# Self-attention group switch: the second group's value weights load through a borrowed feed-forward buffer, and the last two weight splits move later

A Trainium2 kernel in raw Bass, reviewed for correctness before it was run.

## The reference

~~~python
import numpy as np
import jax
import jax.numpy as jnp
def _softmax(x, axis=-1):
    return jax.nn.softmax(x, axis=axis)
def _gelu(x):
    return jax.nn.gelu(x, approximate=True)
def _silu(x):
    return jax.nn.silu(x)
def _sigmoid(x):
    return jax.nn.sigmoid(x)
def _layernorm(x, axis=-1, eps=1e-05):
    m = jnp.mean(x, axis=axis, keepdims=True)
    v = jnp.var(x, axis=axis, keepdims=True)
    return (x - m) / jnp.sqrt(v + eps)
def _scatter_add(tgt, idx, src, axis=0):
    return tgt.at[idx].add(src)
def _segment_sum(src, seg, n):
    return jax.ops.segment_sum(src, seg, n)
kernel_name = 'mk_decoder_postln_d1_seqx_r2_1d0daa'
def setup_inputs(seed: int=0):
    np.random.seed(seed)
    _w = jnp.asarray
    def _rec_inputs():
        import jax
        import jax.numpy as jnp
        _rk = jax.random.key(seed)
        x = -0.0003929 + 0.9999 * jax.random.normal(jax.random.fold_in(_rk, 1), (8, 224, 512), jnp.float32)
        _lenS = 224 - jax.random.randint(jax.random.fold_in(_rk, 7), (8,), 0, max(1, 224 // 4) + 1, jnp.int32)
        _lenS2 = 750 - jax.random.randint(jax.random.fold_in(_rk, 8), (8,), 0, max(1, 750 // 4) + 1, jnp.int32)
        _ctx_768P = jax.random.normal(jax.random.fold_in(_rk, 11), (8, 16, 384), jnp.float32)
        _ctx_768c = jax.random.dirichlet(jax.random.fold_in(_rk, 511), 0.3 * jnp.ones((16,), jnp.float32), (8, 750))
        _ctx_768t = jnp.einsum('bsk,bkd->bsd', _ctx_768c, _ctx_768P)
        _ctx_768t = _ctx_768t * jax.lax.rsqrt(jnp.mean(jnp.square(_ctx_768t)) + 1e-12) * 0.953939
        ctx_768 = 2.09791e-05 + 1.00001 * (_ctx_768t + 0.3 * jax.random.normal(jax.random.fold_in(_rk, 611), (8, 750, 384), jnp.float32))
        return (x, ctx_768)
    x, ctx_768 = _rec_inputs()
    def _L0_attn_setup():
        import jax, jax.numpy as jnp
        import numpy as np
        DIM = 512
        HEADS = 16
        DIM_HEAD = 64
        SOFTCLAMP = 50.0
        def _rmsnorm(x, w):
            eps = jnp.finfo(x.dtype).eps
            var = jnp.mean(jnp.square(x), axis=-1, keepdims=True)
            return x * jax.lax.rsqrt(var + eps) * w
        def _head_rmsnorm(x, gamma):
            norm = jnp.linalg.norm(x, axis=-1, keepdims=True)
            normed = x / jnp.maximum(norm, 1e-12)
            scale = (gamma + 1.0) * DIM_HEAD ** 0.5
            return normed * scale[None, :, None, :]
        key = jax.random.key(seed)
        ks = jax.random.split(key, 7)
        b, n = (4, 1024)
        di = HEADS * DIM_HEAD
        s = 0.02
        return {'tokens': jax.random.normal(ks[0], (b, n, DIM), dtype=jnp.float32), 'norm_w': jnp.ones((DIM,), dtype=jnp.float32), 'Wq': jax.random.normal(ks[1], (DIM, di), dtype=jnp.float32) * s, 'Wkv': jax.random.normal(ks[2], (DIM, 2 * di), dtype=jnp.float32) * s, 'Wo': jax.random.normal(ks[3], (di, DIM), dtype=jnp.float32) * s, 'q_gamma': jnp.zeros((HEADS, DIM_HEAD), dtype=jnp.float32), 'k_gamma': jnp.zeros((HEADS, DIM_HEAD), dtype=jnp.float32)}
    _L0_attn_all = _L0_attn_setup()
    _L0_attn_in = {k: v for k, v in _L0_attn_all.items() if k in ('norm_w', 'Wq', 'Wkv', 'Wo', 'q_gamma', 'k_gamma')}
    del _L0_attn_all
    def _L0_xattn_setup():
        import jax, jax.numpy as jnp
        import numpy as np
        HEADS = 16
        DIM_HEAD = 64
        SCALE = DIM_HEAD ** (-0.5)
        key = jax.random.key(seed)
        ks = jax.random.split(key, 7)
        B, SQ, SKV, QD, CD, ID = (4, 2048, 512, 512, 384, HEADS * DIM_HEAD)
        s = lambda d: 1.0 / np.sqrt(d)
        return {'x': jax.random.normal(ks[0], (B, SQ, QD), jnp.float32), 'context': jax.random.normal(ks[1], (B, SKV, CD), jnp.float32), 'Wq': jax.random.normal(ks[2], (QD, ID), jnp.float32) * s(QD), 'Wk': jax.random.normal(ks[3], (CD, ID), jnp.float32) * s(CD), 'Wv': jax.random.normal(ks[4], (CD, ID), jnp.float32) * s(CD), 'Wo': jax.random.normal(ks[5], (ID, QD), jnp.float32) * s(ID), 'bo': jnp.zeros((QD,), jnp.float32)}
    _L0_xattn_all = _L0_xattn_setup()
    _L0_xattn_in = {k: v for k, v in _L0_xattn_all.items() if k in ('Wq', 'Wk', 'Wv', 'Wo', 'bo')}
    del _L0_xattn_all
    def _L0_ffn_setup():
        import jax, jax.numpy as jnp
        import numpy as np
        HIDDEN = 512
        INNER = 2048
        def _weight_quant(w):
            scale = 1.0 / jnp.clip(jnp.mean(jnp.abs(w)), 1e-05)
            wq = jnp.clip(jnp.round(w * scale), -1.0, 1.0) / scale
            return w + jax.lax.stop_gradient(wq - w)
        def _act_quant(x):
            scale = 127.0 / jnp.clip(jnp.max(jnp.abs(x), axis=-1, keepdims=True), 1e-05)
            xq = jnp.clip(jnp.round(x * scale), -128.0, 127.0) / scale
            return x + jax.lax.stop_gradient(xq - x)
        def _bitlinear(x, w):
            return jnp.einsum('bsi,oi->bso', _act_quant(x), _weight_quant(w))
        key = jax.random.key(seed)
        k0, k1, k2, k3 = jax.random.split(key, 4)
        x = jax.random.normal(k0, (4, 1024, HIDDEN), dtype=jnp.float32)
        w_gate = jax.random.normal(k1, (INNER, HIDDEN), dtype=jnp.float32) / np.sqrt(HIDDEN)
        w_up = jax.random.normal(k2, (INNER, HIDDEN), dtype=jnp.float32) / np.sqrt(HIDDEN)
        w_down = jax.random.normal(k3, (HIDDEN, INNER), dtype=jnp.float32) / np.sqrt(INNER)
        return {'x': x, 'w_gate': w_gate, 'w_up': w_up, 'w_down': w_down}
    _L0_ffn_all = _L0_ffn_setup()
    _L0_ffn_in = {k: v for k, v in _L0_ffn_all.items() if k in ('w_gate', 'w_up', 'w_down')}
    del _L0_ffn_all
    return {'x': x, 'ctx_768': ctx_768, 'L0_attn_norm_w': _L0_attn_in['norm_w'], 'L0_attn_Wq': _L0_attn_in['Wq'], 'L0_attn_Wkv': _L0_attn_in['Wkv'], 'L0_attn_Wo': _L0_attn_in['Wo'], 'L0_attn_q_gamma': _L0_attn_in['q_gamma'], 'L0_attn_k_gamma': _L0_attn_in['k_gamma'], 'L0_xattn_Wq': _L0_xattn_in['Wq'], 'L0_xattn_Wk': _L0_xattn_in['Wk'], 'L0_xattn_Wv': _L0_xattn_in['Wv'], 'L0_xattn_Wo': _L0_xattn_in['Wo'], 'L0_xattn_bo': _L0_xattn_in['bo'], 'L0_ffn_w_gate': _L0_ffn_in['w_gate'], 'L0_ffn_w_up': _L0_ffn_in['w_up'], 'L0_ffn_w_down': _L0_ffn_in['w_down']}
def reference(x, ctx_768, L0_attn_norm_w, L0_attn_Wq, L0_attn_Wkv, L0_attn_Wo, L0_attn_q_gamma, L0_attn_k_gamma, L0_xattn_Wq, L0_xattn_Wk, L0_xattn_Wv, L0_xattn_Wo, L0_xattn_bo, L0_ffn_w_gate, L0_ffn_w_up, L0_ffn_w_down):
    import jax
    import jax.numpy as jnp
    def _L0_attn_ref(tokens, norm_w, Wq, Wkv, Wo, q_gamma, k_gamma):
        import jax, jax.numpy as jnp
        import numpy as np
        DIM = 512
        HEADS = 16
        DIM_HEAD = 64
        SOFTCLAMP = 50.0
        def _rmsnorm(x, w):
            eps = jnp.finfo(x.dtype).eps
            var = jnp.mean(jnp.square(x), axis=-1, keepdims=True)
            return x * jax.lax.rsqrt(var + eps) * w
        def _head_rmsnorm(x, gamma):
            norm = jnp.linalg.norm(x, axis=-1, keepdims=True)
            normed = x / jnp.maximum(norm, 1e-12)
            scale = (gamma + 1.0) * DIM_HEAD ** 0.5
            return normed * scale[None, :, None, :]
        b, n, _ = tokens.shape
        x = _rmsnorm(tokens, norm_w)
        q = x @ Wq
        kv = x @ Wkv
        k, v = jnp.split(kv, 2, axis=-1)
        split = lambda t: t.reshape(b, n, HEADS, DIM_HEAD).transpose(0, 2, 1, 3)
        q, k, v = (split(q), split(k), split(v))
        q = _head_rmsnorm(q, q_gamma)
        k = _head_rmsnorm(k, k_gamma)
        sim = jnp.einsum('bhid,bhjd->bhij', q, k)
        sim = jnp.tanh(sim / SOFTCLAMP) * SOFTCLAMP
        sim = sim * DIM_HEAD ** (-0.5)
        attn = jax.nn.softmax(sim, axis=-1)
        out = jnp.einsum('bhij,bhjd->bhid', attn, v)
        out = out.transpose(0, 2, 1, 3).reshape(b, n, HEADS * DIM_HEAD)
        return out @ Wo
    def _L0_xattn_ref(x, context, Wq, Wk, Wv, Wo, bo):
        import jax, jax.numpy as jnp
        import numpy as np
        HEADS = 16
        DIM_HEAD = 64
        SCALE = DIM_HEAD ** (-0.5)
        b, sq, _ = x.shape
        def split_heads(t):
            return t.reshape(b, -1, HEADS, DIM_HEAD).transpose(0, 2, 1, 3)
        q = split_heads(x @ Wq)
        k = split_heads(context @ Wk)
        v = split_heads(context @ Wv)
        sim = jnp.einsum('bhid,bhjd->bhij', q, k) * SCALE
        attn = jax.nn.softmax(sim, axis=-1)
        out = jnp.einsum('bhij,bhjd->bhid', attn, v)
        out = out.transpose(0, 2, 1, 3).reshape(b, sq, HEADS * DIM_HEAD)
        return out @ Wo + bo
    def _L0_ffn_ref(x, w_gate, w_up, w_down):
        import jax, jax.numpy as jnp
        import numpy as np
        HIDDEN = 512
        INNER = 2048
        def _weight_quant(w):
            scale = 1.0 / jnp.clip(jnp.mean(jnp.abs(w)), 1e-05)
            wq = jnp.clip(jnp.round(w * scale), -1.0, 1.0) / scale
            return w + jax.lax.stop_gradient(wq - w)
        def _act_quant(x):
            scale = 127.0 / jnp.clip(jnp.max(jnp.abs(x), axis=-1, keepdims=True), 1e-05)
            xq = jnp.clip(jnp.round(x * scale), -128.0, 127.0) / scale
            return x + jax.lax.stop_gradient(xq - x)
        def _bitlinear(x, w):
            return jnp.einsum('bsi,oi->bso', _act_quant(x), _weight_quant(w))
        gate = jax.nn.silu(_bitlinear(x, w_gate))
        up = _bitlinear(x, w_up)
        return _bitlinear(gate * up, w_down)
    x = _layernorm(x + _L0_attn_ref(x, L0_attn_norm_w, L0_attn_Wq, L0_attn_Wkv, L0_attn_Wo, L0_attn_q_gamma, L0_attn_k_gamma), axis=-1)
    x = _layernorm(x + _L0_xattn_ref(x, ctx_768, L0_xattn_Wq, L0_xattn_Wk, L0_xattn_Wv, L0_xattn_Wo, L0_xattn_bo), axis=-1)
    x = _layernorm(x + _L0_ffn_ref(x, L0_ffn_w_gate, L0_ffn_w_up, L0_ffn_w_down), axis=-1)
    return x
_drawn_inputs = setup_inputs
def setup_inputs(seed=0):
    import zlib
    import numpy as np
    out = dict(_drawn_inputs(seed))
    spreads = {'L0_attn_norm_w': (1.0, 0.6),
     'L0_attn_q_gamma': (0.0, 0.8),
     'L0_attn_k_gamma': (0.0, 0.8),
     'L0_xattn_bo': (0.0, 0.1)}
    factors = {}
    for name, (base, spread) in spreads.items():
        noise = np.random.default_rng([zlib.crc32(name.encode()), seed]).standard_normal(out[name].shape)
        drawn = base * np.exp(spread * noise) if base else spread * noise
        out[name] = jnp.asarray(drawn.astype(out[name].dtype))
    for name, factor in factors.items():
        out[name] = (out[name] * factor).astype(out[name].dtype)
    return out
~~~

## The kernel before

This version passed the check below.

Parts that the change does not touch are left out, as marked.

~~~python
import math
from collections import namedtuple
from contextlib import ExitStack
import concourse.bass as bass
from concourse import mybir
ALU = mybir.AluOpType
ACT = mybir.ActivationFunctionType
AX = mybir.AxisListType
F32 = mybir.dt.float32
F32R = mybir.dt.float32r
I32 = mybir.dt.int32
BF16 = mybir.dt.bfloat16
P = 128
BANK = 512
HALF = 64
GROUPS = 2
RMS_EPS = 1.1920929e-07
LN_EPS = 1e-5
SOFTCLAMP = 50.0
RSQRT_GUESS = float(0x5F3759DF)
RSQRT_LINKS = 11
ROUND = 1.5 * 2.0 ** 23
# ... lines 23 to 28 left out
class Chain:
# ... lines 30 to 41 left out
    def end(self):
        assert self.n == self.per, (self.n, self.per)
def counter(b, g, steps, ahead=0):
    return lambda per, k: b * per + ((g * steps + ahead) * per + k)
class Batch:
# ... lines 47 to 54 left out
class Map:
    def __init__(self, nc, stage, at):
        self.nc, self.stage, self.at = nc, stage, at
    def __call__(self, name, shape, dt=F32):
# ... lines 59 to 68 left out
def self_attention(nc, ctx, at, psum, shared, x, norm_w, Wq, Wkv, Wo, q_gamma, k_gamma, acc, x1, ff_weights, ff_sum, ff_mean, ff_scale):
    B, N, DM = x.shape
    H, D = q_gamma.shape
    HG = H // GROUPS
    NP = HG // 2
    GC = HG * D
    KC = DM // P
    R = N // 2
    VP = 3 * D
    NB = 4
    AHEAD = 2
    LINKS = 1 + RSQRT_LINKS
    LN_LINKS = 3 + RSQRT_LINKS
    NW = len(ff_weights)
    ff_flat = [flat(w) for w in ff_weights]
    WN = ff_flat[0].shape[1]
    WC = WN // B
# ... lines 86 to 89 left out
    def sem(name):
        return ctx.enter_context(nc.semaphore("sa_" + name))
# ... lines 92 to 94 left out
    HN = 2 * HG + 2
# ... lines 96 to 146 left out
    UNITS = """XT0 XT1 Q0 K0 Q1 K1 V0 T0 V1 T1 T2 T3""".split()
# ... lines 148 to 152 left out
    X_ROWS = {"XT0": slice(0, HALF), "XT1": slice(HALF, R)}
# ... lines 154 to 204 left out
    LAST_USES = ["Q1", "K1", "V1"]
    assert [u for u in UNITS if u in LAST_USES] == LAST_USES
    def weights_after(order):
        return {name: i for i, name in enumerate([name for name, n in order if name in LAST_USES])}
    def looped(g):
        return B - AHEAD
    def batches_of(b, g):
        if not isinstance(b, int):
            return [(g, counter(b, g, B, n)) for n in range(AHEAD + 1)]
        there = [0 <= g * B + b + n < GROUPS * B for n in range(AHEAD + 1)]
        return [((g * B + b + n) // B, counter(b, g, B, n)) if there[n] else None for n in range(AHEAD + 1)]
    def last_of_group(b, g, n):
        return isinstance(b, int) and (g * B + b + n) % B == B - 1 and (g * B + b + n) // B + 1 < GROUPS
    def filled_count(u, at):
        return at(plan.uses[slot[u]], plan.nth[u] + 1)
    def drained_count(u, at):
        return at(plan.uses[slot[u]], plan.nth[u] + 2)
    def free_count(u, at):
        return at(plan.uses[slot[u]], plan.nth[u] + 1)
    def step_before(u, at):
        return at(plan.uses[slot[u]], 1)
    def sync(sp):
        sp.dma_start(wnorm[:, :], norm_w.rearrange("(k p) -> p k", p=P), allow_slow_non_contiguous=True).then_inc(consts, 16)
        for t, gamma in enumerate((q_gamma, k_gamma)):
            sp.dma_start(gam[:, t, :], gamma.rearrange("(p t) d -> (t d) p", t=2),
                         allow_slow_non_contiguous=True).then_inc(consts, 16)
        def load_weights(g, which):
            c0 = g * GC
            blocks = [Wq[:, c0:c0 + GC], Wkv[:, c0:c0 + GC], Wkv[:, H * D + c0:H * D + c0 + GC], Wo[c0:c0 + GC, :]]
            for i in which:
                n = 4 * g + i
                if n >= 2:
                    sp.wait_ge(w_done, n - 1)
                sp.dma_start(stage[:, n % 2], blocks[i].rearrange("(k p) n -> p k n", p=P)).then_inc(w_in[n % 2], 16)
        def load_rows(src, before):
            if before:
                sp.wait_ge(filled[slot["XT1"]], filled_count("XT1", before))
                sp.wait_ge(ss_done, before(2, 2))
            sp.dma_start(xin[:, :, :], src.rearrange("(c r) n -> r c n", r=R)).then_inc(x_in, 16)
        def row(t, b):
            return t[bass.ds(b, 1)].rearrange("o s n -> (o s) n")
        def load_feed_forward(b, before):
            if before:
                sp.wait_ge(ff_added, before(NW, NW))
            for m in range(NW):
                sp.dma_start(ff_in[:, m, :], ff_flat[m][:, bass.ds(b * WC + (WC if before else 0), WC)]).then_inc(ff_loaded[m], 16)
        load_rows(x[0], None)
        load_weights(0, range(2))
# ... lines 253 to 258 left out
        def store(g, b):
            at = counter(b, g, B)
            if g:
                sp.wait_ge(y_done, counter(b, 0, B)(2, 2))
            else:
                sp.wait_ge(drained[slot["Y1"]], drained_count("Y1", at))
            dst = x1 if g else acc
            sp.dma_start(dst[b].rearrange("(c r) n -> r c n", r=R), y[:, :, :]).then_inc(stored, 16)
        for g in range(GROUPS):
            with sp.Fori(0, B - AHEAD - 1) as b:
                load_rows(row(x, b + AHEAD + 1), counter(b, g, B, AHEAD))
                if g == 0:
                    load_feed_forward(b, counter(b, g, B))
                store(g, b)
            for b in range(B - AHEAD - 1, B if g + 1 < GROUPS else B - 2):
                if g + 1 < GROUPS:
                    if b == B - 2:
                        load_weights(g + 1, range(2, 4))
                    load_rows(x[b + AHEAD + 1 - B], counter(b, g, B, AHEAD))
                if g == 0 and b + 1 < B:
                    load_feed_forward(b, counter(b, g, B))
                store(g, b)
        def last_stores():
            store(GROUPS - 1, B - 1)
            sp.wait_ge(stored, 16 * (GROUPS * B + 1))
        return lambda: store(GROUPS - 1, B - 2), last_stores
    def gpsimd(pool):
        make_identity(pool, ident, made)
        pool.memset(zero[:, :], 0.0).then_inc(made, 1)
        pool.memset(ones[:, :], 1.0).then_inc(made, 1)
        pool.wait_ge(made, 4)
        for t, value in ((v_hi, 1.0), (v_lo, 0.0)):
            pool.memset(t[:, :, :, D:2 * D].bitcast(F32), value).then_inc(pads, 1)
        ORDER = steps("""P1 P2 P3 B0 P4 P5 P6 P7 B1 B2 B3 P0+""")
        def split_weights(h, at):
            pool.wait_ge(p_hi_done, at(HG, h + 1))
            pool.tensor_tensor(p_lo[:, h % NB, :], pr[:, h % NB, :], f32(p_hi[:, h % NB, :]), ALU.subtract).then_inc(p_split, 1)
        def split_output(p, at):
            pool.wait_ge(drained[slot[f"O{p}"]], drained_count(f"O{p}", at))
            if p == 0:
                pool.wait_ge(drained[slot["Y1"]], step_before("Y1", at))
            pool.tensor_tensor(o_hi[:, p, :], o32[:, p % 2, :], zero[:, 0:1].to_broadcast([P, N]), ALU.add).then_inc(o_hi_done, 1)
            pool.wait_ge(o_hi_done, at(NP, p + 1))
            pool.tensor_tensor(o_lo[:, p, :], o32[:, p % 2, :], f32(o_hi[:, p, :]), ALU.subtract).then_inc(o_split, 1)
        def do(name, at):
            if name[0] == "P":
# ... lines 305 to 320 left out
    def tensor(pe):
# ... lines 322 to 401 left out
        ORDER = steps("""S1 O0 O1 S2 Q0+ O2 O3 K0+ S3 O4 O5 Q1+ O6 O7 K1+ V0+ Y0 T0+ V1+ S0+ T1+ T2+ Y1 T3+ X++""")
        PROJECTED = [u for u in UNITS if u[0] != "X"]
        WEIGHTS_FOR = {next(u for u in PROJECTED if u[0] == kind): i + 1 for i, kind in enumerate("QKV")}
# ... lines 405 to 417 left out
        def step(b, g):
            batches = batches_of(b, g)
            for name, n in ORDER:
                if batches[n]:
                    if name in WEIGHTS_FOR and isinstance(b, int) and (b + n) % B == 0:
                        pe.wait_ge(w_done, 4 * batches[n][0] + WEIGHTS_FOR[name])
                    elif name == "Y0":
                        pe.wait_ge(w_done, 4 * batches[n][0] + 4)
                    do(name, batches[n][1])
        for b in range(-AHEAD, 0):
# ... lines 428 to 433 left out
        def add_totals():
            pe.wait_ge(made, 4)
            pe.wait_ge(ff_summed, 1)
            pe.wait_ge(*drained_last("P2"))
            pe.matmul(bank["P2"][:, 0:NW], ones[:, :], ff_sum[:, :], start=True, stop=True).then_inc(ff_total, 1)
        def last(name):
            if name == "total":
                add_totals()
            else:
                if name == "Y0":
                    pe.wait_ge(w_done, 4 * GROUPS)
                do(name, counter(B - 1, GROUPS - 1, B))
        return last
    def scalar(act):
# ... lines 448 to 455 left out
        def transposed_qk(g, u, at):
            p = int(u[1])
            act.wait_ge(filled[slot[u]], filled_count(u, at))
            act.activation(q_hi[:, p, :], ps(u)[:, 0:N], ACT.Copy).then_inc(t_hi_done, 1)
            act.activation(k_hi[:, p, :], ps(u)[:, N:2 * N], ACT.Copy, scale=gam[:, 1, g * NP + p:g * NP + p + 1]).then_inc(t_hi_done, 1)
        def clamp(h, at):
            u = f"S{h}"
            act.wait_ge(filled[slot[u]], filled_count(u, at))
            act.activation(th[:, h % NB, :], ps(u)[0:R, 0:2 * N], ACT.Tanh, scale=1.0 / SOFTCLAMP).then_inc(drained[slot[u]], 1)
        def exponentials(h, at):
            act.wait_ge(drained[slot[f"S{h}"]], drained_count(f"S{h}", at))
            act.activation(pr[:, h % NB, :], th[:, h % NB, :], ACT.Exp, scale=SOFTCLAMP * float(D) ** -0.5).then_inc(p_done, 1)
        def weights_hi(h, at):
            act.wait_ge(p_done, at(HG, h + 1))
            act.activation(p_hi[:, h % NB, :], pr[:, h % NB, :], ACT.Copy).then_inc(p_hi_done, 1)
        def weight_sums(p, at):
            u = f"O{p}"
            act.wait_ge(filled[slot[u]], filled_count(u, at))
            if p >= 2:
                act.wait_ge(drained[slot[f"O{p - 2}"]], drained_count(f"O{p - 2}", at))
            act.activation(sums[0:HALF, p % 2, :], ps(u)[HALF:P, 0:N], ACT.Copy).then_inc(sums_done, 1)
            act.activation(sums[HALF:P, p % 2, :], ps(u)[0:HALF, N:2 * N], ACT.Copy).then_inc(sums_done, 1)
        def split_weights(n):
            i = n % 4
            act.wait_ge(w_in[n % 2], 16 * (n // 2 + 1))
            if i == 0:
                act.wait_ge(consts, 16 * 3)
            for k in range(KC):
                scale = 1.0 if i == 3 else wnorm[:, k:k + 1]
                act.activation(w_hi[i][:, k, :], stage[:, n % 2, k, :], ACT.Copy, scale=scale).then_inc(w_hi_done, 1)
        def transposed_x(u, at):
            act.wait_ge(filled[slot[u]], filled_count(u, at))
            act.activation(x_columns(xt_hi, u), x_blocks(u), ACT.Copy).then_inc(xt_hi_done, 1)
        def values_hi(c, at):
            u = f"V{c}"
            act.wait_ge(filled[slot[u]], filled_count(u, at))
            act.wait_ge(norm_own[0], at(LINKS, LINKS))
            act.activation(pair_view(v_hi, c), ps(u)[0:R, :].rearrange("r (p t d) -> r p t d", t=2, d=D),
                           ACT.Copy, scale=rq[:, 0, 2 * HG + c:2 * HG + c + 1]).then_inc(v_hi_done, 1)
        def add_magnitudes(m, b):
            act.wait_ge(ff_loaded[m], counter(b, 0, B)(16, 16))
            act.activation(ff_in[:, m, :], ff_in[:, m, :], ACT.Abs,
                           accum_out=ff_part[:, m, bass.ds(b, 1)]).then_inc(ff_added, 1)
        def load_residual(g, b, at):
            act.wait_ge(drained[slot["Y1"]], step_before("Y1", at))
            if g:
                act.wait_ge(stored, counter(b, 0, B)(16, 32))
            src = acc if g else x
            act.dma_start(res[:, :, :], src[b].rearrange("(c r) n -> r c n", r=R)).then_inc(res_in, 16)
        ORDER = steps("""A2 A3 E2 E3 P2 B0 A4 P3 W0 Q0+ E4 A5 P4 E5 W1 B1 P5 K0+ A6 A7 E6 E7 P6 B2 P7 W2 Q1+ B3 L K1+ V0+ T0+ X++ V1+
                   A0+ A1+ T1+ T2+ E0+ P0+ E1+ P1+ T3+ XT0++ XT1++""")
        WEIGHTS_AFTER = weights_after(ORDER)
# ... lines 508 to 523 left out
        def step(b, g):
            batches = batches_of(b, g)
            for name, n in ORDER:
                if batches[n]:
                    if isinstance(b, int) and g * B + b + n == 0:
                        if name == "Q0":
                            split_weights(0)
                            split_weights(1)
                        elif name == "Q1":
                            split_weights(2)
                        elif name == "T0":
                            act.wait_ge(gam_ready, 2)
                    do(name, batches[n][0], b, batches[n][1])
                    if name == "T3" and isinstance(b, int) and g * B + b + n == 0:
                        split_weights(3)
                    if name in WEIGHTS_AFTER and last_of_group(b, g, n):
                        split_weights(4 * (g + 1) + WEIGHTS_AFTER[name])
        for b in range(-AHEAD, 0):
            step(b, 0)
        for g in range(GROUPS):
            with act.Fori(0, looped(g)) as b:
                step(b, g)
            for b in range(looped(g), B if g + 1 < GROUPS else B - 1):
                step(b, g)
            if g + 1 < GROUPS:
                act.wait_ge(filled[slot["Y1"]], counter(B - 1, g, B)(plan.uses[slot["Y1"]], plan.nth["Y1"] + 1))
                split_weights(4 * (g + 1) + 3)
        return lambda name: do(name, GROUPS - 1, B - 1, counter(B - 1, GROUPS - 1, B))
    def vector(dve):
        ROWS = slice(2 * HG, 2 * HG + 2)
        def mean_squares(at):
            dve.wait_ge(ss_done, at(2, 2))
            dve.tensor_scalar(guard[:, :], ss[:, :], 1e-24 / DM, 1e-24 * RMS_EPS, ALU.mult, ALU.add).then_inc(rows_done, 1)
            dve.tensor_scalar(ssq[:, 0, ROWS], ss[:, :], 1.0 / DM, RMS_EPS, ALU.mult, ALU.add).then_inc(rows_done, 1)
        def head_norms(u, at):
            i, c = "QK".index(u[0]), int(u[1])
            dve.wait_ge(sq_done, at(4, SQUARED.index(u) + 1))
            dve.tensor_reduce(ssq[:, c, i * HG:i * HG + HG], sq[:, 2 * c + i, :].rearrange("r (h d) -> r h d", d=D),
                              AX.X, ALU.add).then_inc(reduced[c], 1)
# ... lines 563 to 589 left out
        def transposed_qk(g, u, at):
# ... lines 591 to 593 left out
            dve.scalar_tensor_tensor(k_lo[:, p, :], ps(u)[:, N:2 * N], gam[:, 1, g * NP + p:g * NP + p + 1], f32(k_hi[:, p, :]),
                                     ALU.mult, ALU.subtract).then_inc(drained[slot[u]], 1)
        def invert_sums(p, at):
            dve.wait_ge(sums_done, at(2 * NP, 2 * p + 2))
# ... lines 598 to 613 left out
        def layernorm_link(link, b):
# ... lines 615 to 617 left out
            if link == 0:
                for c in range(2):
                    dve.wait_ge(drained[slot[f"Y{c}"]], drained_count(f"Y{c}", counter(b, 1, B)))
                dve.bn_stats(stats[:, 0, :], y[:, 0, :])
                dve.bn_stats(stats[:, 1, :], y[:, 1, :]).then_inc(ln_own, 1)
# ... lines 623 to 630 left out
            else:
                for c in range(2):
                    dve.tensor_scalar(y[:, c, :], y[:, c, :], mv[:, c, 0:1], rs[:, c:c + 1], ALU.subtract, ALU.mult).then_inc(y_done, 1)
        for used in drained.values():
            dve.sem_inc(used, 1)
        dve.sem_inc(stored, 16)
        dve.wait_ge(consts, 16 * 3)
        dve.tensor_scalar(gam[:, :, :], gam[:, :, :], 1.0, float(D) ** 0.5, ALU.add, ALU.mult).then_inc(gam_ready, 1)
        dve.wait_ge(gam_ready, 1)
        dve.tensor_tensor(gam[:, 1, :], gam[:, 0, :], gam[:, 1, :], ALU.mult).then_inc(gam_ready, 1)
        dve.wait_ge(gam_ready, 2)
        def weights_lo(n):
            i = n % 4
            for k in range(KC):
                dve.wait_ge(w_hi_done, KC * n + k + 1)
                scale = 1.0 if i == 3 else wnorm[:, k:k + 1]
                lo = dve.scalar_tensor_tensor(w_lo[i][:, k, :], stage[:, n % 2, k, :], scale, f32(w_hi[i][:, k, :]), ALU.mult, ALU.subtract)
            lo.then_inc(w_done, 1)
        def transposed_x(u, at):
            t = int(u[2])
            dve.wait_ge(xt_hi_done, at(2, t + 1))
            dve.tensor_tensor(x_columns(xt_lo, u), x_blocks(u), f32(x_columns(xt_hi, u)), ALU.subtract).then_inc(drained[slot[u]], 1)
        def values_lo(c, at):
            u = f"V{c}"
            dve.wait_ge(v_hi_done, at(2, c + 1))
            rows = ps(u)[0:R, :].rearrange("r (p t d) -> r p t d", t=2, d=D)
            for t in range(2):
                at_v = slice(2 * D * t, 2 * D * t + D)
                lo = dve.scalar_tensor_tensor(v_lo[:, c, :, at_v], rows[:, :, t, :], rq[:, 0, 2 * HG + c:2 * HG + c + 1],
                                              f32(v_hi[:, c, :, at_v]), ALU.mult, ALU.subtract)
            lo.then_inc(drained[slot[u]], 1)
        ORDER = steps("""HK0+ D1 N0.0+ N0.1+ N0.2+ N0.3+ N0.4+ N0.5+ N0.6+ N0.7+ N0.8+ N0.9+ N0.10+ I2 N0.11+ Q0+ K0+ D2 I3 HQ1+ D3
                   HK1+ N1.0+ N1.1+ N1.2+ N1.3+ N1.4+ N1.5+ N1.6+ N1.7+ N1.8+ N1.9+ N1.10+ N1.11+ Q1a+ K1a+ Q1b+ K1b+ T0+ V0+ Y0
                   V1+ T1+ T2+ G++ Y1 F0 T3+ XT0++ XT1++ F1 F2 F3 F4 F5 F6 F7 F8 F9 F10 I0+ D0+ F11 F12 HQ0++ F13 F14 I1+""")
        WEIGHTS_AFTER = {"T0": 0, "V0": 1, "V1": 2}
        SQUARED = ["Q0", "K0", "Q1", "K1"]
        def do(name, g, b, at):
            if name == "G":
                mean_squares(at)
            elif name[0] == "F":
                if g:
                    layernorm_link(int(name[1:]), b)
            elif name[0] == "X":
                transposed_x(name, at)
            elif name[0] == "T":
                transposed_qk(g, name, at)
            elif name[0] == "H":
# ... lines 678 to 684 left out
        def step(b, g):
            batches = batches_of(b, g)
            for name, n in ORDER:
                if batches[n] and not (isinstance(b, int) and g * B + b + n == GROUPS * B - 1 and name[0] in "ID") and not (
                        isinstance(b, int) and g * B + b == GROUPS * B - 2 and name[0] == "F"):
                    if isinstance(b, int) and g * B + b + n == 0:
                        if name == "HQ0":
                            weights_lo(0)
                            weights_lo(1)
                        elif name == "HQ1":
                            weights_lo(2)
                    do(name, batches[n][0], b, batches[n][1])
                    if name == "T3" and isinstance(b, int) and g * B + b + n == 0:
                        weights_lo(3)
                    if name == "Y1" and last_of_group(b, g, n):
                        weights_lo(4 * (g + 1) + 3)
                    if name in WEIGHTS_AFTER and last_of_group(b, g, n):
                        weights_lo(4 * (g + 1) + WEIGHTS_AFTER[name])
        for b in range(-AHEAD, 0):
            step(b, 0)
        for g in range(GROUPS):
            with dve.Fori(0, looped(g)) as b:
                step(b, g)
            for b in range(looped(g), B if g + 1 < GROUPS else B - 1):
                step(b, g)
            if g == 0:
                dve.wait_ge(ff_added, NW * B)
                dve.tensor_reduce(ff_sum[:, :], ff_part[:, :, :], AX.X, ALU.add).then_inc(ff_summed, 1)
        def mean_magnitudes():
            dve.wait_ge(ff_total, 1)
            dve.tensor_scalar(ff_mean[:, :], bank["P2"][:, 0:NW], 1.0 / (P * WN), 1e-5, ALU.mult, ALU.max).then_inc(ff_meaned, 1)
            dve.wait_ge(ff_meaned, 1)
            dve.reciprocal(ff_scale[:, :], ff_mean[:, :]).then_inc(ff_scaled, 1)
        def last(name):
            if name == "total":
                mean_magnitudes()
            elif name[0] == "E":
                layernorm_link(int(name[1:]), B - 2)
            else:
# ... lines 724 to 734 left out
def cross_attention(nc, ctx_mem, mem, psum, shared, sa_free, sa_projected, sa_stage_free, ff_scaled, x1, ctx, Wq, Wk, Wv, Wo, bo, acc, x2, ff_held, ff_weights, ff_ternary, ff_scale):
    B, N, DM = x1.shape
    _, S, CD = ctx.shape
    H = Wq.shape[1] // HALF
    D = HALF
    HG = H // GROUPS
    NP = HG // 2
    GC = HG * D
    KC, CC = DM // P, CD // P
    R = N // 2
    J = 126
    JC = -(-S // J)
    J0 = [min(J * j, S - J) for j in range(JC)]
    JL = S - J * (JC - 1)
    JN = [J] * (JC - 2) + [JL, J]
    JH = JC // 2
    SH = S // 2 + 1
    S1 = S - SH
    SK = S // 2
    VH = HG // 2
    VC = VH * D
    assert GC == BANK and R <= P and SH <= BANK and JC == 6 and SH % 2 == 0 and S % 2 == 0 and HG == 8 and KC == 4 and CC == 3
    NW = len(ff_weights)
    ff_flat = [flat(w) for w in ff_weights]
    to_flat = [flat(w) for w in ff_ternary]
    WN = ff_flat[0].shape[1]
    WB = B - 2
    WC = -(-WN // (GROUPS * WB) // 16) * 16
    ff_at = [min(WC * s, WN - WC) for s in range(GROUPS * WB)]
    PB = 3
    def steps(order):
        return [(name.rstrip("+"), name.endswith("+")) for name in order.split()]
    def sem(name):
        return ctx_mem.enter_context(nc.semaphore("ca_" + name))
# ... lines 769 to 793 left out
    xt_kept = nc.dram_tensor("xt_kept", [B, P, 2, KC, N], F32, kind="Internal").ap()
    ct_kept = nc.dram_tensor("ct_kept", [B, P, 2, CC, S], F32, kind="Internal").ap()
# ... lines 796 to 823 left out
    CACHED = ("XT", "CT")
    ROWS = {"a": slice(0, HALF), "b": slice(HALF, R)}
    TURN = ("P0", "P1", "T", "O")
    FRONT = steps("""S1 CT00+ XT0+ O0 O1 S2 O2 S3 O3 O4 O5 O6 XT1+ O7 total CT01+ CT02+ CT10+ Y0 CT11+ CT12+ Y1 Q0+ K00+ K01+
                     K10+ S0.0+ K11+ Q1+ K20+ S0.1+ K21+ Q2+ T0.0+ S1.0+ T1.0+ Q3+ V00+ V01+ V02+ V03+ T0.1+ S1.1+ T1.1+ V04+
                     V05+ ~+ K30+ O0+ V10+ O1+ K31+ V11+ T2.0+ S2.0+ T3.0+ V12+ V13+ V14+ V15+""")
    CROSS_FRONT = [token for token in FRONT if token[1]]
    ORDERS = [steps("""XT0+ XT1+ T2.1 S2.1 T3.1 Q0+ Q1+ CT00+ O2 CT01+ CT02+ O3 CT10+ CT11+ V00+ CT12+ Q2+ T4.0 S3.0 T5.0 V01+
# ... lines 832 to 840 left out
    LAST = steps("""V13 T2.1 T3.1 S2.1 O2 O3 T4.0 S3.0 T5.0 V14 V15 T4.1 S3.1 T5.1 O4 T6.0 O5 x! ~ T7.0 u0! T6.1 T7.1 u1! O6
                    O7 u2! y! u3! Y0 Y1""")
    WORK = [(2 * p + odd, k) for p in range(NP) for k in range(2) for odd in range(2)]
# ... lines 844 to 857 left out
    UNITS = [kind_of(order, "XCQKV") for order in ORDERS]
    FRONT_UNITS = kind_of(CROSS_FRONT, "XCQKV")
    assert sorted(FRONT_UNITS) == sorted(UNITS[0]) and sorted(UNITS[1]) == sorted(u for u in UNITS[0] if u[0:2] not in CACHED)
    LATE = kind_of(LAST, "V")
    assert sorted(UNITS[2] + LATE) == sorted(UNITS[1]) and all(u[0:2] == "V1" for u in LATE)
    front_plan, plans, last_plan = banks(CROSS_FRONT, TURN[0:2], "T0.0"), [banks(order) for order in ORDERS], banks(LAST)
    LOOPS = [B - 1, B - 1, 1]
    def uses(plan, s):
        return plan.uses.get(s, 0)
    def uses_before(plan, s):
        n = B * GROUPS * HG if s in ("SA", "SB") else 0
        for earlier, times in ((front_plan, 1), *zip(plans, LOOPS)):
# ... lines 870 to 875 left out
    class Step:
        def __init__(self, plan, count):
            self.plan, self.count = plan, count
        def __call__(self, u):
# ... lines 880 to 942 left out
    ff_chunk = ff_chunk[:, 0:WC]
    def looped(g):
        return B - 1 - g
    def after(b, g):
        return None if g + 1 == GROUPS and b == B - 1 else batch(b, g, 1)
    def scores_count(h, c, at, drains=0):
        return at(HG, 2 * (h // 2) + c + 1) + drains
    def nth(h, k):
        return WORK.index((h, k)) + 1
    def weights_view(h, c, x, lo):
        rows = ROWS[x]
        return big[0:J, h % 2, :, int(lo), c * R + rows.start:c * R + rows.stop]
    def blocks_view(bank, x):
        width = ROWS[x].stop - ROWS[x].start
        return bank[0:J, 0:JC * width].rearrange("s (j r) -> s j r", r=width)
    def v_view(vh, j, lo):
        v = v_st[:, j, :, :]
        first, step = (D, D) if lo else (0, 3 * D)
# ... lines 961 to 969 left out
    FRONT_USE, FIRST_USE = first_uses(FRONT_UNITS), first_uses(UNITS[1])
    CHUNKS = [[(i, k) for i in [*first, 3] for k in range(blocks_k[i])] for first in (sorted(FRONT_USE, key=FRONT_USE.get), (0, 1, 2))]
    W = len(CHUNKS[0])
    WP = W - blocks_k[3]
    assert WP % 2 == 0 and W % 2 == 0
    SPLIT_AT_SWITCH = {B - 2: {"K20": [0], "V05": [1], "V10": [2], "K21": [3], "V13": [4], "V14": [5], "V15": [6]},
# ... lines 976 to 979 left out
    EARLY = range(2, 8)
    def waiting(n):
        if n >= W and n % W in EARLY:
            at = n % W - EARLY.start
# ... lines 984 to 989 left out
    def sync(sp):
        def load_weights(g, first, last):
            c0 = g * GC
            blocks = [Wq[:, c0:c0 + GC], Wk[:, c0:c0 + GC], Wv[:, c0:c0 + GC], Wo[c0:c0 + GC, :]]
            for at, (i, k) in enumerate(CHUNKS[g][first:last], first):
                n = g * W + at
                if g and at in EARLY:
                    sp.dma_start(waiting(n), blocks[i][k * P:k * P + P, :]).then_inc(spare_in, 16)
                    continue
                if n >= WP + 2:
                    sp.wait_ge(w_done, n - 7 if g and at in (EARLY.stop, EARLY.stop + 1) else n - 1)
                sp.dma_start(stage[:, n % 2, :], blocks[i][k * P:k * P + P, :]).then_inc(w_in[n % 2], 16)
        def load_x(src, before):
            if before:
# ... lines 1004 to 1011 left out
        HALVES = (slice(0, JH * J), slice(JH * J, S))
# ... lines 1013 to 1025 left out
        def store(g, b):
            if g:
                sp.wait_ge(y_done, counter(b, 0, B)(2, 2))
            else:
                summed = step_of(b, g)("Y1")
# ... lines 1031 to 1043 left out
        def load_feed_forward(s, m):
            if m == 0 and s % WB == 0:
                sp.wait_ge(w_done, W * (s // WB + 1))
            if s or m:
                sp.wait_ge(ff_out, 16 * (NW * s + m))
            sp.dma_start(ff_chunk, ff_flat[m][:, ff_at[s]:ff_at[s] + WC]).then_inc(ff_in, 16)
        def store_feed_forward(s, m):
            sp.wait_ge(ff_done, NW * s + m + 1)
            sp.dma_start(to_flat[m][:, ff_at[s]:ff_at[s] + WC], ff_small).then_inc(ff_out, 16)
        def hold(m, done, also=None):
# ... lines 1054 to 1058 left out
        def rest(ff_first, ff_second, ff_third, ff_fourth):
# ... lines 1060 to 1067 left out
            for g in range(GROUPS):
                for b in range(B):
# ... lines 1070 to 1074 left out
                    elif b == WB and g + 1 < GROUPS:
                        sp.wait_ge(ff_out, 16 * NW * WB)
                        load_weights(g + 1, 0, 2)
                    elif b == B - 1 and g + 1 < GROUPS:
                        load_weights(g + 1, 8, 10)
                    elif b == B - 2 and g + 1 == GROUPS:
                        sp.wait_ge(ff_out, 16 * NW * WB * GROUPS)
                        hold(0, step_of(b, g)("Q3"), ff_first)
                        hold(1, step_of(b, g)("K31"))
# ... lines 1084 to 1117 left out
    def gpsimd(pool):
        def normalise(h, c, at):
            pool.wait_ge(rec_done, at(2 * HG, nth(h, c)))
            w = pr[:, h % PB, c, :]
            pool.tensor_tensor(w, w, rec[:, h % PB, c:c + 1].to_broadcast([R, S]), ALU.mult).then_inc(norm_done, 1)
        def split_output(p, at, st):
# ... lines 1124 to 1128 left out
            pool.wait_ge(o_hi_done, at(NP, p + 1))
            pool.tensor_tensor(o_lo[:, p, :], o32[:, p % 2, :], f32(o_hi[:, p, :]), ALU.subtract).then_inc(o_split, 1)
        ORDERS = [steps("""N4.1 N5.1 FR0 B1 FC0 N6.0 N7.0 FT0 N6.1 N7.1 A FR1 B2 FC1 N0.0+ N1.0+ FT1 KX N0.1+ N1.1+ FR2 B3 FC2
                           N2.0+ N3.0+ FT2 N2.1+ N3.1+ L B0+ N4.0+ N5.0+ KC"""),
# ... lines 1133 to 1136 left out
        def add_bias(b):
            pool.wait_ge(res_in, counter(b, 0, B)(16, 16))
            v = bias[:, :]
            pool.tensor_tensor(res[:, :, :], res[:, :, :], bass.AP(bias, v.offset, [v.ap[0], (0, 2), (1, DM)]), ALU.add).then_inc(bias_added, 1)
        rs_chain = Chain(pool, rs_own, 3 * 4)
        def refine_rsqrt(b):
            rs_chain.step(counter(b, 0, B))
            pool.wait_ge(guess_done, counter(b, 0, B)(1, 1))
            pool.sem_inc(rs_begun, 1)
            for n in range(3):
# ... lines 1147 to 1153 left out
        def round_weights(m, at):
            pool.wait_ge(ff_in, at(16 * NW, 16 * (m + 1)))
            pool.sem_inc(ff_turns, 1)
            pool.tensor_scalar(ff_chunk, ff_chunk, ff_scale[:, m:m + 1], ROUND, ALU.mult, ALU.add).then_inc(ff_rounded, 1)
        def clip_weights(m, at):
            pool.wait_ge(ff_rounded, at(NW, m + 1))
            pool.sem_inc(ff_turns, 1)
            pool.tensor_scalar(ff_chunk, ff_chunk, ROUND - 1.0, ROUND + 1.0, ALU.max, ALU.min).then_inc(ff_clipped, 1)
        def ternary_weights(m, at):
            pool.wait_ge(ff_clipped, at(NW, m + 1))
            pool.sem_inc(ff_turns, 1)
            pool.tensor_scalar(ff_small, ff_chunk, -ROUND, None, ALU.add).then_inc(ff_done, 1)
# ... lines 1166 to 1215 left out
    def tensor(pe):
# ... lines 1217 to 1293 left out
        def transpose_weights(h, c, at, st):
            tiles = [(st(f"T{h}.{c}{x}"), rows) for x, rows in ROWS.items()]
            for to, _ in tiles:
                pe.wait_ge(to.free, to.nth_free)
            pe.wait_ge(norm_done, at(2 * HG, nth(h, c)))
            pe.sem_inc(t_begun, 1)
            for j in range(JC):
# ... lines 1301 to 1337 left out
        def step(g, b, at, ahead, weights=0):
            st = step_of(b, g)
            for name, next_batch in ORDERS[order_of(b, g)]:
                if next_batch and weights and name in weights_for(g + 1):
                    pe.wait_ge(w_done, weights + weights_for(g + 1)[name])
                if name == "Y0":
                    pe.wait_ge(w_done, W * (g + 1))
                do(name, ahead if next_batch else at, st)
        def first(name):
            for sa_done in sa_free(name):
                pe.wait_ge(*sa_done)
            if name in weights_for(0):
                pe.wait_ge(w_done, weights_for(0)[name])
            do(name, at_front, at_front_step)
        def front(last):
# ... lines 1353 to 1369 left out
    def scalar(act):
        def split_weights(g, which):
            for n in which:
                n += g * W
# ... lines 1374 to 1378 left out
                elif n >= W and n % W in EARLY:
                    act.wait_ge(spare_in, 16 * len(EARLY))
                    source = waiting(n)
                else:
                    act.wait_ge(w_in[n % 2], 16 * (loads_before(n) + 1))
                    source = waiting(n)
                act.activation(w_hi[i][:, k, :], source, ACT.Copy, scale=scale).then_inc(w_hi_done, 1)
        def kept(u, at):
            if u == "XT0":
# ... lines 1388 to 1390 left out
        def hi_of(u, at, st):
# ... lines 1392 to 1394 left out
            if u[0] == "X":
                t = int(u[2])
                act.activation(xt_hi[:, 2 * t:2 * t + 2, :], st(u).bank[:, 0:2 * N].rearrange("p (k n) -> p k n", k=2),
                               ACT.Copy).then_inc(xt_hi_done, 1)
            elif u[0] == "C":
                j0, j1 = keys_of(u)
                act.activation(ct_hi[:, int(u[3]), j0:j1], st(u).bank[:, 0:j1 - j0], ACT.Copy).then_inc(ct_hi_done, 1)
            elif u[0] == "Q":
                act.activation(q_hi[:, int(u[1]), :], st(u).bank[:, 0:N], ACT.Copy).then_inc(q_hi_done, 1)
            elif u[0] == "K":
                p, a = int(u[1]), int(u[2])
# ... lines 1406 to 1425 left out
        ORDERS = [steps("""XT0+ XT1+ T2.1a T2.1b T3.1a T3.1b S4.1 Q0+ S5.1 Q1+ CT00+ O2 CT01+ CT02+ O3 CT10+ CT11+ V00+ CT12+
# ... lines 1427 to 1475 left out
    def vector(dve):
# ... lines 1477 to 1567 left out
        ORDERS = [steps("""XT0+ XT1+ T2.1a T2.1b M4.1 M5.1 T3.1a T3.1b R4.1 Q0+ R5.1 Q1+ CT00+ O2 CT01+ CT02+ O3 CT10+ CT11+
# ... lines 1569 to 1663 left out
def feed_forward(nc, ctx, at, psum, ident, ca_free, held, x2, F, wt, wmean, out):
    M, DM = x2.shape
    KC, FC, FB = DM // P, F // P, F // BANK
    T = M // P
    OC = DM // P
    assert M % P == 0 and DM == BANK and FB == 4 and KC == 4
    def sem(name):
        return ctx.enter_context(nc.semaphore("ff_" + name))
# ... lines 1672 to 1915 left out
    def vector(dve):
        for used in (xq_done, y_summed):
            dve.sem_inc(used, 1)
        X = 5
        LN = 4
        H = 2 + 2
        FIRST = H + 3 * X
# ... lines 1923 to 2059 left out
def layers(nc, base, held, x, ctx_768, norm_w, Wq, Wkv, Wo, q_gamma, k_gamma, xWq, xWk, xWv, xWo, bo, acc1, x1, acc2, x2, weights,
           ternary, total, mean, scale, out):
    EARLY = 66208
    with ExitStack() as ctx:
        start = -(-nc.sbuf_base // 32) * 32
        ctx.enter_context(nc.sbuf_tensor("arena", [P, nc.sbuf_top - nc.sbuf_base - 64], mybir.dt.uint8))
# ... lines 2066 to 2070 left out
        psum = {s: ctx.enter_context(nc.psum_tensor(f"att_ps_{s}", [P, 2 * BANK], F32)) for s in ("SA", "SB")}
        psum.update({s: ctx.enter_context(nc.psum_tensor(f"att_ps_{s}", [P, BANK], F32)) for s in ("T", "O", "P0", "P1")})
# ... lines 2073 to 2136 left out
def decoder_layer(nc, x, ctx_768, norm_w, Wq, Wkv, Wo, q_gamma, k_gamma, xWq, xWk, xWv, xWo, bo, w_gate, w_up, w_down, out):
    def rows(name):
        return nc.dram_tensor(name, x.shape, F32, kind="Internal").ap()
    acc1, x1, acc2, x2 = rows("acc1"), rows("x1"), rows("acc2"), rows("x2")
    weights = [w_gate, w_up, w_down]
    ternary = [nc.dram_tensor(f"ternary{m}", w.shape, BF16, kind="Internal").ap() for m, w in enumerate(weights)]
    size = 2 * sum(w.shape[0] // P * w.shape[1] for w in weights)
    with ExitStack() as ctx:
        def per_weight(name):
            return ctx.enter_context(nc.sbuf_tensor("ff_" + name, [P, len(weights)], F32))
        total, mean, scale = per_weight("total"), per_weight("mean"), per_weight("scale")
        ctx.enter_context(nc.sbuf_tensor("at_held", [P, size], mybir.dt.uint8))
# ... lines 2149 to 2155 left out
_INS = ["x", "ctx_768", "L0_attn_norm_w", "L0_attn_Wq", "L0_attn_Wkv", "L0_attn_Wo", "L0_attn_q_gamma", "L0_attn_k_gamma",
        "L0_xattn_Wq", "L0_xattn_Wk", "L0_xattn_Wv", "L0_xattn_Wo", "L0_xattn_bo", "L0_ffn_w_gate", "L0_ffn_w_up", "L0_ffn_w_down"]
def kernel(**inputs):
# ... lines 2159 to 2164 left out
    for name in _INS:
        a = _np.ascontiguousarray(inputs[name])
        arrays[f"in_{name}_dram"] = a
        args.append(nc.dram_tensor(f"in_{name}_dram", a.shape, _mybir.dt.from_np(a.dtype), kind="ExternalInput").ap())
    shape = inputs["x"].shape
    args.append(nc.dram_tensor("out_dram", shape, _mybir.dt.float32, kind="ExternalOutput").ap())
# ... lines 2171 to 2174 left out
~~~

## The change

At the switch from head group 0 to group 1, the value weights (n = 6) no longer queue for a `stage` slot. They load into the first 2048 columns of `ff_in`, which is idle between two chunks of feed-forward weights. SP can therefore start that load as soon as ScalarE has summed chunk 6, and chunk 7 waits until the weights have been split. The low half of the value weights moves behind `XT1`. ScalarE's half of the split of the output weights (n = 7) moves inside its first step of group 1, and VectorE's low half moves behind its last step of group 0, so that ScalarE and VectorE stall less at the switch.

~~~diff
--- before.py
+++ after.py
@@ -220,8 +220,12 @@
     def drained_count(u, at):
         return at(plan.uses[slot[u]], plan.nth[u] + 2)
     def free_count(u, at):
         return at(plan.uses[slot[u]], plan.nth[u] + 1)
+    SPARE = 6
+    spare = ff_in[:, :, :].rearrange("p m n -> p (m n)")[:, 0:KC * GC].rearrange("p (k n) -> p k n", n=GC)
+    def waiting(n):
+        return spare if n == SPARE else stage[:, n % 2]
     def step_before(u, at):
         return at(plan.uses[slot[u]], 1)
     def sync(sp):
         sp.dma_start(wnorm[:, :], norm_w.rearrange("(k p) -> p k", p=P), allow_slow_non_contiguous=True).then_inc(consts, 16)
@@ -232,11 +236,13 @@
             c0 = g * GC
             blocks = [Wq[:, c0:c0 + GC], Wkv[:, c0:c0 + GC], Wkv[:, H * D + c0:H * D + c0 + GC], Wo[c0:c0 + GC, :]]
             for i in which:
                 n = 4 * g + i
-                if n >= 2:
+                if n == SPARE:
+                    sp.wait_ge(ff_added, NW * (B - 1))
+                elif n >= 2:
                     sp.wait_ge(w_done, n - 1)
-                sp.dma_start(stage[:, n % 2], blocks[i].rearrange("(k p) n -> p k n", p=P)).then_inc(w_in[n % 2], 16)
+                sp.dma_start(waiting(n), blocks[i].rearrange("(k p) n -> p k n", p=P)).then_inc(w_in[n % 2], 16)
         def load_rows(src, before):
             if before:
                 sp.wait_ge(filled[slot["XT1"]], filled_count("XT1", before))
                 sp.wait_ge(ss_done, before(2, 2))
@@ -275,8 +281,10 @@
                     if b == B - 2:
                         load_weights(g + 1, range(2, 4))
                     load_rows(x[b + AHEAD + 1 - B], counter(b, g, B, AHEAD))
                 if g == 0 and b + 1 < B:
+                    if b == B - 2:
+                        sp.wait_ge(w_done, SPARE + 1)
                     load_feed_forward(b, counter(b, g, B))
                 store(g, b)
         def last_stores():
             store(GROUPS - 1, B - 1)
@@ -481,9 +489,9 @@
             if i == 0:
                 act.wait_ge(consts, 16 * 3)
             for k in range(KC):
                 scale = 1.0 if i == 3 else wnorm[:, k:k + 1]
-                act.activation(w_hi[i][:, k, :], stage[:, n % 2, k, :], ACT.Copy, scale=scale).then_inc(w_hi_done, 1)
+                act.activation(w_hi[i][:, k, :], waiting(n)[:, k, :], ACT.Copy, scale=scale).then_inc(w_hi_done, 1)
         def transposed_x(u, at):
             act.wait_ge(filled[slot[u]], filled_count(u, at))
             act.activation(x_columns(xt_hi, u), x_blocks(u), ACT.Copy).then_inc(xt_hi_done, 1)
         def values_hi(c, at):
@@ -535,20 +543,22 @@
                             act.wait_ge(gam_ready, 2)
                     do(name, batches[n][0], b, batches[n][1])
                     if name == "T3" and isinstance(b, int) and g * B + b + n == 0:
                         split_weights(3)
+                    if name == "W0" and isinstance(b, int) and b == 0 and g:
+                        act.wait_ge(filled[slot["Y1"]], counter(B - 1, g - 1, B)(plan.uses[slot["Y1"]], plan.nth["Y1"] + 1))
+                        split_weights(4 * g + 3)
                     if name in WEIGHTS_AFTER and last_of_group(b, g, n):
                         split_weights(4 * (g + 1) + WEIGHTS_AFTER[name])
         for b in range(-AHEAD, 0):
             step(b, 0)
         for g in range(GROUPS):
-            with act.Fori(0, looped(g)) as b:
+            if g:
+                step(0, g)
+            with act.Fori(1 if g else 0, looped(g)) as b:
                 step(b, g)
             for b in range(looped(g), B if g + 1 < GROUPS else B - 1):
                 step(b, g)
-            if g + 1 < GROUPS:
-                act.wait_ge(filled[slot["Y1"]], counter(B - 1, g, B)(plan.uses[slot["Y1"]], plan.nth["Y1"] + 1))
-                split_weights(4 * (g + 1) + 3)
         return lambda name: do(name, GROUPS - 1, B - 1, counter(B - 1, GROUPS - 1, B))
     def vector(dve):
         ROWS = slice(2 * HG, 2 * HG + 2)
         def mean_squares(at):
@@ -643,9 +653,9 @@
             i = n % 4
             for k in range(KC):
                 dve.wait_ge(w_hi_done, KC * n + k + 1)
                 scale = 1.0 if i == 3 else wnorm[:, k:k + 1]
-                lo = dve.scalar_tensor_tensor(w_lo[i][:, k, :], stage[:, n % 2, k, :], scale, f32(w_hi[i][:, k, :]), ALU.mult, ALU.subtract)
+                lo = dve.scalar_tensor_tensor(w_lo[i][:, k, :], waiting(n)[:, k, :], scale, f32(w_hi[i][:, k, :]), ALU.mult, ALU.subtract)
             lo.then_inc(w_done, 1)
         def transposed_x(u, at):
             t = int(u[2])
             dve.wait_ge(xt_hi_done, at(2, t + 1))
@@ -661,9 +671,9 @@
             lo.then_inc(drained[slot[u]], 1)
         ORDER = steps("""HK0+ D1 N0.0+ N0.1+ N0.2+ N0.3+ N0.4+ N0.5+ N0.6+ N0.7+ N0.8+ N0.9+ N0.10+ I2 N0.11+ Q0+ K0+ D2 I3 HQ1+ D3
                    HK1+ N1.0+ N1.1+ N1.2+ N1.3+ N1.4+ N1.5+ N1.6+ N1.7+ N1.8+ N1.9+ N1.10+ N1.11+ Q1a+ K1a+ Q1b+ K1b+ T0+ V0+ Y0
                    V1+ T1+ T2+ G++ Y1 F0 T3+ XT0++ XT1++ F1 F2 F3 F4 F5 F6 F7 F8 F9 F10 I0+ D0+ F11 F12 HQ0++ F13 F14 I1+""")
-        WEIGHTS_AFTER = {"T0": 0, "V0": 1, "V1": 2}
+        WEIGHTS_AFTER = {"T0": 0, "V0": 1}
         SQUARED = ["Q0", "K0", "Q1", "K1"]
         def do(name, g, b, at):
             if name == "G":
                 mean_squares(at)
@@ -695,10 +705,10 @@
                             weights_lo(2)
                     do(name, batches[n][0], b, batches[n][1])
                     if name == "T3" and isinstance(b, int) and g * B + b + n == 0:
                         weights_lo(3)
-                    if name == "Y1" and last_of_group(b, g, n):
-                        weights_lo(4 * (g + 1) + 3)
+                    if name == "XT1" and last_of_group(b, g, 1):
+                        weights_lo(4 * (g + 1) + 2)
                     if name in WEIGHTS_AFTER and last_of_group(b, g, n):
                         weights_lo(4 * (g + 1) + WEIGHTS_AFTER[name])
         for b in range(-AHEAD, 0):
             step(b, 0)
@@ -707,8 +717,9 @@
                 step(b, g)
             for b in range(looped(g), B if g + 1 < GROUPS else B - 1):
                 step(b, g)
             if g == 0:
+                weights_lo(4 * (g + 1) + 3)
                 dve.wait_ge(ff_added, NW * B)
                 dve.tensor_reduce(ff_sum[:, :], ff_part[:, :, :], AX.X, ALU.add).then_inc(ff_summed, 1)
         def mean_magnitudes():
             dve.wait_ge(ff_total, 1)
~~~

## The check

The check is the build for the chip, then a run in the instruction-level simulator with its race detector on. The run must end, and the outputs must be finite and agree with the reference within bounds. The ways it can end:

A. it passes
B. a data race: two accesses to the same memory (SBUF, PSUM or DRAM) that nothing orders, a PSUM bank conflict among them
C. a semaphore race: a wait that different increments can meet, or an increment or clear that is not ordered with a wait and can change what the wait sees
D. deadlock or hang: instructions wait on each other for ever, whether the build finds the cycle, the simulator stops, or the run times out
E. NaN or inf turns up in an output or on the way
F. wrong values: finite, but they differ from the reference by more than the check allows
G. a read of memory that was never written or still holds another tile's data, or an access out of bounds
H. the build refuses the kernel: no space, an operand or instruction that the hardware rules do not allow, or a check of the builder such as low-precision accumulation
I. the chip stops the program with an error

## The review, before the run

Constants: B = 8, GROUPS = 2, AHEAD = 2, NW = 3, KC = 4, GC = 512, WC = 1024. Loads n = 4..7 are group 1's Q, K, V and output weights.

**Shape of `spare`.** `ff_in` has 3 × 1024 floats per partition and `spare` takes 2048 of them, viewed as [128, 4, 512]. This fits, and both are float32.

**Data in `spare`.**
- Chunk 6 is read and rewritten by `add_magnitudes` at step 6. The n = 6 load waits for `ff_added` ≥ 21 = 3 × 7, so those accesses are finished.
- ScalarE reads `spare` after `w_in[0]` ≥ 64, which is the sum of all four loads on that semaphore. VectorE reads it behind `w_hi_done`.
- Chunk 7 overwrites it after `sp.wait_ge(w_done, SPARE + 1)`, which is `weights_lo(6)`.

These accesses are ordered.

**`stage[1]`.** Load n = 7 still waits for `w_done` ≥ 6, so `weights_lo(5)` has read the slot. Safe.

**`w_hi` and `w_lo`.**
- Index 2 is rewritten after `V1+` of batch 7 has filled, and PE's first V0 of group 1 waits for `w_done` ≥ 7.
- Index 3 is rewritten after the same `filled[slot["Y1"]]` count as before, and Y0 of group 1 waits for 8.
- VectorE still produces `w_done` in the order 4, 5, 6, 7, and ScalarE produces `w_hi_done` in the same order.

**Deadlock.**
- `weights_lo(6)` follows XT1 in VectorE's step 6. That needs ScalarE's XT1, which comes after `split_weights(6)`.
- ScalarE's W0 in step 7 needs chunk 7, which needs only `weights_lo(6)` from step 6.
- `weights_lo(7)` follows VectorE's I1+ of step 7. That needs ScalarE's B1 of step (0, 1), which comes after W0 and the new `split_weights(7)`. The split needs only load 7 and a Y1 already filled.

No cycle was found.

**Loop peeling.** ScalarE runs `step(0, 1)` and then `Fori(1, 6)`. Batches 0..6 of group 1 each run once, and the counters use the true b. Group 1 has no `last_of_group`. Safe.

**Semaphore `w_in[0]`, the place that deserves the least trust.** Loads 0, 2, 4 and 6 each add 16. ScalarE waits for 16, 32, 48 and 64 through `act.wait_ge(w_in[n % 2], 16 * (n // 2 + 1))`.

Before the change, load 6 waited for `w_done` ≥ 5. That implies `weights_lo(4)`, hence `split_weights(4)`, hence that ScalarE had passed its wait for 48. Load 4's increments were thus known to have landed before load 6 was issued.

Now load 6 waits only for `ff_added` ≥ 21. ScalarE gives that at W2 of step 6. Its order reads `P7 W2 Q1+ B3 L K1+`, and `split_weights(4)`, with the wait for 48, comes after Q1+ of the same step. So the new condition is met before that wait has run.

No earlier SP wait stands behind ScalarE's wait for 48 either. Load 4 can only come from SP's prologue, because the loop issues only `range(2, 4)`. The `filled`, `ss_done`, `drained` and `ff_added` waits do not depend on ScalarE having passed its wait for 48.

Loads 4 and 6 are therefore two DMAs on one semaphore, and SP issues load 6 without that wait for 48 behind it. If nothing else orders them, the wait for 48 can be met by 32 plus any 16 of their 32 engine increments. The Trainium skill's DMA page (DMA: Bandwidth & Descriptors) says that completion is not FIFO per issuing engine and asks for one semaphore per in-flight slot.

In simulated time load 4 landed long ago, so values should be right; a check by ordering may still see an ambiguous wait. The rest of the code avoids this pattern: `ff_loaded[m]` is one semaphore per weight, and cross attention's early loads use `spare_in` and wait for its full total. What could save the change is a detector that treats one queue's DMAs as completing in order.

**Numerics.** The same splits run with the same scales. Nothing changes.

Chances: A 0.27, B 0.05, C 0.60, D 0.03, E 0.005, F 0.015, G 0.01, H 0.015, I 0.005.

Forecast: C

## The result

The version deadlocked.

~~~text
DeadlockException: Deadlock detected!
simulate(): machine quiescent with 26 timeline(s) still parked — deadlock:
  core 0 I-10477: parked on SemWait { wait: SyncWait { sync_type: semaphore, id: 121, ant_name: Some("sa_w_hi_done"), wait_mode: sem_ge_imm, wait_value: Some(25), wait_reg: None }, receive_overhead_ns: 7 }
  core 0 I-10479: parked on DeviceAcquire { device: Engine { engine: DVE, component: WAIT_STAGE }, role: OTHER, parts: DeviceParts { mask: 65535, mode: 0 } }
  core 0 I-10481: parked on DeviceAcquire { device: Engine { engine: DVE, component: WAIT_STAGE }, role: OTHER, parts: DeviceParts { mask: 65535, mode: 0 } }
  core 0 I-10483: parked on DeviceAcquire { device: Engine { engine: DVE, component: WAIT_STAGE }, role: OTHER, parts: DeviceParts { mask: 65535, mode: 0 } }
  core 0 I-10485: parked on DeviceAcquire { device: Engine { engine: DVE, component: WAIT_STAGE }, role: OTHER, parts: DeviceParts { mask: 65535, mode: 0 } }
  core 0 I-10487: parked on DeviceAcquire { device: Engine { engine: DVE, component: WAIT_STAGE }, role: OTHER, parts: DeviceParts { mask: 65535, mode: 0 } }
  core 0 I-10489: parked on DeviceAcquire { device: Engine { engine: DVE, component: WAIT_STAGE }, role: OTHER, parts: DeviceParts { mask: 65535, mode: 0 } }
  core 0 I-10491: parked on DeviceAcquire { device: Engine { engine: DVE, component: WAIT_STAGE }, role: OTHER, parts: DeviceParts { mask: 65535, mode: 0 } }
  core 0 I-10493: parked on DeviceAcquire { device: Engine { engine: DVE, component: WAIT_STAGE }, role: OTHER, parts: DeviceParts { mask: 65535, mode: 0 } }
  core 0 I-10501: parked on DeviceAcquire { device: Engine { engine: DVE, component: ISSUE_QUEUE }, role: OTHER, parts: DeviceParts { mask: 65535, mode: 0 } }
  core 0 I-175: parked on SemWait { wait: SyncWait { sync_type: semaphore, id: 122, ant_name: Some("sa_w_done"), wait_mode: sem_ge_imm, wait_value: Some(1), wait_reg: None }, receive_overhead_ns: 0 }
  core 0 I-1835: parked on SemWait { wait: SyncWait { sync_type: semaphore, id: 122, ant_name: Some("sa_w_done"), wait_mode: sem_ge_imm, wait_value: Some(1), wait_reg: None }, receive_overhead_ns: 12 }
  core 0 I-710: parked on SemWait { wait: SyncWait { sync_type: semaphore, id: 138, ant_name: Some("sa_p_hi_done"), wait_mode: sem_ge_imm, wait_value: Some(1), wait_reg: None }, receive_overhead_ns: 35 }
  core 0 I-712: parked on DeviceAcquire { device: Engine { engine: Pool, component: WAIT_STAGE }, role: OTHER, parts: DeviceParts { mask: 65535, mode: 0 } }
  core 0 I-8088: park
~~~

## The repair

A later version passed the same check. Against the failing version:

~~~diff
--- before.py
+++ after.py
@@ -700,19 +700,19 @@
                     if isinstance(b, int) and g * B + b + n == 0:
                         if name == "HQ0":
                             weights_lo(0)
                             weights_lo(1)
                         elif name == "HQ1":
                             weights_lo(2)
                     do(name, batches[n][0], b, batches[n][1])
                     if name == "T3" and isinstance(b, int) and g * B + b + n == 0:
                         weights_lo(3)
-                    if name == "XT1" and last_of_group(b, g, 1):
+                    if name == "XT1" and isinstance(b, int) and b == B - 2 and g + 1 < GROUPS:
                         weights_lo(4 * (g + 1) + 2)
                     if name in WEIGHTS_AFTER and last_of_group(b, g, n):
                         weights_lo(4 * (g + 1) + WEIGHTS_AFTER[name])
         for b in range(-AHEAD, 0):
             step(b, 0)
         for g in range(GROUPS):
             with dve.Fori(0, looped(g)) as b:
                 step(b, g)
             for b in range(looped(g), B if g + 1 < GROUPS else B - 1):
~~~

## Why

**The fault.** VectorE's `step` gained this trigger:

`if name == "XT1" and last_of_group(b, g, 1):` followed by `weights_lo(4 * (g + 1) + 2)`

The helper is `isinstance(b, int) and (g * B + b + n) % B == B - 1 and (g * B + b + n) // B + 1 < GROUPS`. With B = 8 it is true at g = 0, b = 6, where the sum is 7. It is also true in the prologue, `for b in range(-AHEAD, 0): step(b, 0)`, at b = -2. There the sum is -1, Python gives `-1 % 8 == 7`, and `-1 // 8 + 1 == 0 < 2`.

Every other printed use of the helper passes the same `n` that selects the name's batch, behind `if batches[n]`. Whenever the sum is -1, that entry is `None`, so the wrapped value never mattered. `XT1++` carries n = 2, and at b = -2 `batches[2]` is batch 0, which exists. The literal 1 therefore tests a different batch from the one the guard checked.

**The events.** In VectorE's order for b = -2, `G`, `XT0` and `XT1` come first, then the unintended `weights_lo(6)`. Only after that comes `HQ0++`, whose block holds `weights_lo(0)` and `weights_lo(1)`.

`weights_lo(6)` begins with `dve.wait_ge(w_hi_done, KC * n + k + 1)`, which is 4 × 6 + 0 + 1 = 25. That is the printed wait on `sa_w_hi_done` for 25. The DVE instructions parked on WAIT_STAGE and ISSUE_QUEUE are queued on the same engine.

The value 25 needs `split_weights(0)` to `(5)` and one increment of `split_weights(6)`. On ScalarE that last call stands after `V1` of step 6. ScalarE can raise the count to at most 8:
- `split_weights(2)` waits for `w_in[0]` ≥ 32, which needs load 2.
- Load 2 is issued behind `sp.wait_ge(w_done, n - 1)`, that is `w_done` ≥ 1.
- The first `w_done` increment that should come is at the end of `weights_lo(0)`, behind the stuck VectorE wait. `weights_lo(6)` itself never reaches its own increment.

This closes the cycle VectorE → ScalarE → SP → VectorE. The two waits on `sa_w_done` for 1 fit load 2 on SP and PE's `4 * batches[n][0] + WEIGHTS_FOR[name]` at Q0 of batch 0. Pool's wait on `sa_p_hi_done` for 1 is downstream, since batch 0 never gets projected.

**The repair.** The condition becomes `isinstance(b, int) and b == B - 2 and g + 1 < GROUPS`. It holds only at b = 6, g = 0. The prologue's -2 and -1 do not match, a loop register is not an `int`, and group 1 fails the last test. `weights_lo(6)` is then emitted once, after `weights_lo(4)` and `(5)`, which follow `T0` and `V0` in the same step. This removes the cause rather than hiding it, and that version passed. It is the only changed line, so the `spare` view, the new SP waits, the loop peeling and the late `split_weights(7)` have no part in the deadlock.

**Not settled.** The message names no loop trip; the trip follows from the value 25 and the arithmetic. Which of I-175 and I-1835 is SP and which is PE is not shown, and the list is cut off at I-8088. The sharing of `w_in[0]` by loads 4 and 6 is unchanged in the passing version. The check accepts it, and no run shows what a chip would do with it.

## On a chip

The program would hang on a chip as well, because the wait for 25 is in the emitted code and VectorE's queue is strict FIFO, so `weights_lo(0)` behind it never runs. This rests on the code, on the Trainium skill's page "PSUM — Partial Sum Buffer" for the queue order, and on its page "Debugging Trainium Hangs", which lists unsatisfiable semaphore waits as a cause of kernel-level hangs.

## The review in hindsight

The step that went wrong is "`weights_lo(6)` follows XT1 in VectorE's step 6." It took the trigger to fire only there. Its one remark on where the helper does not fire was at the other end, under ScalarE's loop peeling ("Group 1 has no `last_of_group`."), and it never evaluated the condition in the prologue, b = -2 and b = -1. Substituting b = -2 into the printed helper gives `-1 % 8 == 7`, which is true, and `XT1++` has an existing batch there. A second clue was that the literal 1 replaced `n`, although `XT1` carries n = 2. `KC * n + k + 1` would then have given a wait for 25 ahead of `HQ0` in the printed `ORDER`.

The forecast was C, for the wait on `w_in[0]`, with D at 0.03. The later version leaves those lines untouched and passed, so that sharing is not something this check rejects. The review itself guessed at what might save it, "a detector that treats one queue's DMAs as completing in order", but the run does not show that this is the reason. The checks of `spare`, `stage[1]` and the loop peeling were consistent with the passing run.

## What to carry to other kernels

When generated code gets a new trigger, evaluate its condition for every trip on which `step` is called, prologue trips with negative indices included: in Python `-1 % 8` is 7. Check that the batch a predicate tests is the one the surrounding guard has proved to exist; a literal in place of the loop's `n` can break that pairing. Count how many times each one-off block is emitted, and place its first emission in engine order before clearing it of deadlock.
